# The runtime choice between the split-precision and the full fp32 form of the last MLP stage, in the Tensor, Scalar and Vector programs

A Trainium2 kernel in raw Bass, reviewed for correctness before it was run.

## The reference

~~~python
import numpy as np
import jax
import jax.numpy as jnp
def _softmax(x, axis=-1):
    return jax.nn.softmax(x, axis=axis)
def _gelu(x):
    return jax.nn.gelu(x, approximate=True)
def _silu(x):
    return jax.nn.silu(x)
def _sigmoid(x):
    return jax.nn.sigmoid(x)
def _layernorm(x, axis=-1, eps=1e-05):
    m = jnp.mean(x, axis=axis, keepdims=True)
    v = jnp.var(x, axis=axis, keepdims=True)
    return (x - m) / jnp.sqrt(v + eps)
def _scatter_add(tgt, idx, src, axis=0):
    return tgt.at[idx].add(src)
def _segment_sum(src, seg, n):
    return jax.ops.segment_sum(src, seg, n)
kernel_name = 'mk_flamingo_gated_d2_seqx_r4_4bfe82'
def setup_inputs(seed: int=0):
    np.random.seed(seed)
    _w = jnp.asarray
    def _rec_inputs():
        import jax
        import jax.numpy as jnp
        _rk = jax.random.key(seed)
        x = -0.0003929 + 0.9999 * jax.random.normal(jax.random.fold_in(_rk, 1), (4, 1024, 256), jnp.float32)
        _lenS = 1024 - jax.random.randint(jax.random.fold_in(_rk, 7), (4,), 0, max(1, 1024 // 4) + 1, jnp.int32)
        _lenS2 = 77 - jax.random.randint(jax.random.fold_in(_rk, 8), (4,), 0, max(1, 77 // 4) + 1, jnp.int32)
        _ctx_1024P = jax.random.normal(jax.random.fold_in(_rk, 11), (4, 16, 256), jnp.float32)
        _ctx_1024c = jax.random.dirichlet(jax.random.fold_in(_rk, 511), 0.3 * jnp.ones((16,), jnp.float32), (4, 77))
        _ctx_1024t = jnp.einsum('bsk,bkd->bsd', _ctx_1024c, _ctx_1024P)
        _ctx_1024t = _ctx_1024t * jax.lax.rsqrt(jnp.mean(jnp.square(_ctx_1024t)) + 1e-12) * 0.953939
        ctx_1024 = 4.13588e-05 + 0.999923 * (_ctx_1024t + 0.3 * jax.random.normal(jax.random.fold_in(_rk, 611), (4, 77, 256), jnp.float32))
        _validS = jnp.arange(1024)[None, :] < _lenS[:, None]
        _validS2 = jnp.arange(77)[None, :] < _lenS2[:, None]
        _causal = jnp.tril(jnp.ones((1024, 1024), dtype=bool))
        mask_BxS2_bf0 = jnp.logical_not(jnp.ones((4, 77), dtype=bool))
        _g = jax.random.normal(jax.random.fold_in(_rk, 9001), (2, 2), jnp.float32)
        _g = jnp.sign(_g) * jnp.maximum(jnp.abs(_g), 1.0) + (_g == 0) * 1.0
        g_xattn = _g[0]
        g_ffn = _g[1]
        return (x, ctx_1024, mask_BxS2_bf0, g_xattn, g_ffn)
    x, ctx_1024, mask_BxS2_bf0, g_xattn, g_ffn = _rec_inputs()
    def _L0_xattn_setup():
        import jax, jax.numpy as jnp
        import numpy as np
        H = 256
        B = 8
        L_CHAR = 512
        L_SUB = 256
        def _linear(x, W, b):
            return jnp.einsum('blh,oh->blo', x, W) + b
        def _interp_linear(x, out_len):
            L_in = x.shape[1]
            pos = (jnp.arange(out_len, dtype=x.dtype) + 0.5) * (L_in / out_len) - 0.5
            pos = jnp.clip(pos, 0.0, L_in - 1)
            lo = jnp.floor(pos).astype(jnp.int32)
            hi = jnp.minimum(lo + 1, L_in - 1)
            w = (pos - lo.astype(x.dtype))[None, :, None]
            return x[:, lo] * (1 - w) + x[:, hi] * w
        key = jax.random.key(seed)
        ks = jax.random.split(key, 18)
        s = 0.02
        inp = {'char_emb': jax.random.normal(ks[0], (B, L_CHAR, H), jnp.float32), 'subword_emb': jax.random.normal(ks[1], (B, L_SUB, H), jnp.float32)}
        names = ['Wq_c', 'Wk_s', 'Wv_s', 'Wq_s', 'Wk_c', 'Wv_c']
        for i, n in enumerate(names):
            inp[n] = jax.random.normal(ks[2 + 2 * i], (H, H), jnp.float32) * s
            inp['b' + n[1:]] = jax.random.normal(ks[3 + 2 * i], (H,), jnp.float32) * s
        inp['Wg'] = jax.random.normal(ks[14], (H, 2 * H), jnp.float32) * s
        inp['bg'] = jax.random.normal(ks[15], (H,), jnp.float32) * s
        return inp
    _L0_xattn_all = _L0_xattn_setup()
    _L0_xattn_in = {k: v for k, v in _L0_xattn_all.items() if k in ('Wq_c', 'bq_c', 'Wk_s', 'bk_s', 'Wv_s', 'bv_s', 'Wq_s', 'bq_s', 'Wk_c', 'bk_c', 'Wv_c', 'bv_c', 'Wg', 'bg')}
    del _L0_xattn_all
    def _L0_ffn_setup():
        import jax, jax.numpy as jnp
        import numpy as np
        B, S, D, H, DOUT, E, K = (4, 512, 256, 256, 256, 8, 2)
        key = jax.random.key(seed)
        k1, k2, k3, k4 = jax.random.split(key, 4)
        x = jax.random.normal(k1, (B, S, D), dtype=jnp.float32)
        Wr = jax.random.normal(k2, (D, E), dtype=jnp.float32) * 0.02
        Wi = jax.random.normal(k3, (E, D, H), dtype=jnp.float32) * 0.02
        Wo = jax.random.normal(k4, (E, H, DOUT), dtype=jnp.float32) * 0.02
        return {'x': x, 'Wr': Wr, 'Wi': Wi, 'Wo': Wo}
    _L0_ffn_all = _L0_ffn_setup()
    _L0_ffn_in = {k: v for k, v in _L0_ffn_all.items() if k in ('Wr', 'Wi', 'Wo')}
    del _L0_ffn_all
    def _L1_xattn_setup():
        import jax, jax.numpy as jnp
        import numpy as np
        B, LX, LY, D = (32, 256, 128, 256)
        key = jax.random.key(seed)
        k1, k2, k3, k4 = jax.random.split(key, 4)
        x = jax.random.normal(k1, (B, LX, D), dtype=jnp.float32)
        y = jax.random.normal(k2, (B, LY, D), dtype=jnp.float32)
        y_mask = jnp.zeros((B, LY), dtype=bool)
        W = jax.random.normal(k3, (D, D), dtype=jnp.float32) * (1.0 / np.sqrt(D))
        b = jax.random.normal(k4, (D,), dtype=jnp.float32) * 0.01
        return {'x': x, 'y': y, 'y_mask': y_mask, 'W': W, 'b': b}
    _L1_xattn_all = _L1_xattn_setup()
    _L1_xattn_in = {k: v for k, v in _L1_xattn_all.items() if k in ('W', 'b')}
    del _L1_xattn_all
    def _L1_ffn_setup():
        import jax, jax.numpy as jnp
        import numpy as np
        D_IN, D_HID = (256, 1024)
        def _ternary(key, shape):
            return jax.random.randint(key, shape, -1, 2).astype(jnp.float32)
        def _tlin(x, w, s):
            return jnp.einsum('bsi,oi->bso', x, w) * s
        key = jax.random.key(seed)
        ks = jax.random.split(key, 12)
        inv = lambda fan: 1.0 / np.sqrt(fan).astype(np.float32)
        return {'x': jax.random.normal(ks[0], (4, 512, D_IN), dtype=jnp.float32), 'w1_w': _ternary(ks[1], (D_HID, D_IN)), 'w1_s': jax.random.uniform(ks[2], (D_HID,), dtype=jnp.float32) * inv(D_IN), 'w2_w': _ternary(ks[3], (D_HID, D_IN)), 'w2_s': jax.random.uniform(ks[4], (D_HID,), dtype=jnp.float32) * inv(D_IN), 'h1_w': _ternary(ks[5], (D_HID, D_HID)), 'h1_s': jax.random.uniform(ks[6], (D_HID,), dtype=jnp.float32) * inv(D_HID), 'h2_w': _ternary(ks[7], (D_HID, D_HID)), 'h2_s': jax.random.uniform(ks[8], (D_HID,), dtype=jnp.float32) * inv(D_HID), 'w3_w': _ternary(ks[9], (D_IN, D_HID)), 'w3_s': jax.random.uniform(ks[10], (D_IN,), dtype=jnp.float32) * inv(D_HID)}
    _L1_ffn_all = _L1_ffn_setup()
    _L1_ffn_in = {k: v for k, v in _L1_ffn_all.items() if k in ('w1_w', 'w1_s', 'w2_w', 'w2_s', 'h1_w', 'h1_s', 'h2_w', 'h2_s', 'w3_w', 'w3_s')}
    del _L1_ffn_all
    return {'x': x, 'ctx_1024': ctx_1024, 'mask_BxS2_bf0': mask_BxS2_bf0, 'g_xattn': g_xattn, 'g_ffn': g_ffn, 'L0_xattn_Wq_c': _L0_xattn_in['Wq_c'], 'L0_xattn_bq_c': _L0_xattn_in['bq_c'], 'L0_xattn_Wk_s': _L0_xattn_in['Wk_s'], 'L0_xattn_bk_s': _L0_xattn_in['bk_s'], 'L0_xattn_Wv_s': _L0_xattn_in['Wv_s'], 'L0_xattn_bv_s': _L0_xattn_in['bv_s'], 'L0_xattn_Wq_s': _L0_xattn_in['Wq_s'], 'L0_xattn_bq_s': _L0_xattn_in['bq_s'], 'L0_xattn_Wk_c': _L0_xattn_in['Wk_c'], 'L0_xattn_bk_c': _L0_xattn_in['bk_c'], 'L0_xattn_Wv_c': _L0_xattn_in['Wv_c'], 'L0_xattn_bv_c': _L0_xattn_in['bv_c'], 'L0_xattn_Wg': _L0_xattn_in['Wg'], 'L0_xattn_bg': _L0_xattn_in['bg'], 'L0_ffn_Wr': _L0_ffn_in['Wr'], 'L0_ffn_Wi': _L0_ffn_in['Wi'], 'L0_ffn_Wo': _L0_ffn_in['Wo'], 'L1_xattn_W': _L1_xattn_in['W'], 'L1_xattn_b': _L1_xattn_in['b'], 'L1_ffn_w1_w': _L1_ffn_in['w1_w'], 'L1_ffn_w1_s': _L1_ffn_in['w1_s'], 'L1_ffn_w2_w': _L1_ffn_in['w2_w'], 'L1_ffn_w2_s': _L1_ffn_in['w2_s'], 'L1_ffn_h1_w': _L1_ffn_in['h1_w'], 'L1_ffn_h1_s': _L1_ffn_in['h1_s'], 'L1_ffn_h2_w': _L1_ffn_in['h2_w'], 'L1_ffn_h2_s': _L1_ffn_in['h2_s'], 'L1_ffn_w3_w': _L1_ffn_in['w3_w'], 'L1_ffn_w3_s': _L1_ffn_in['w3_s']}
def reference(x, ctx_1024, mask_BxS2_bf0, g_xattn, g_ffn, L0_xattn_Wq_c, L0_xattn_bq_c, L0_xattn_Wk_s, L0_xattn_bk_s, L0_xattn_Wv_s, L0_xattn_bv_s, L0_xattn_Wq_s, L0_xattn_bq_s, L0_xattn_Wk_c, L0_xattn_bk_c, L0_xattn_Wv_c, L0_xattn_bv_c, L0_xattn_Wg, L0_xattn_bg, L0_ffn_Wr, L0_ffn_Wi, L0_ffn_Wo, L1_xattn_W, L1_xattn_b, L1_ffn_w1_w, L1_ffn_w1_s, L1_ffn_w2_w, L1_ffn_w2_s, L1_ffn_h1_w, L1_ffn_h1_s, L1_ffn_h2_w, L1_ffn_h2_s, L1_ffn_w3_w, L1_ffn_w3_s):
    import jax
    import jax.numpy as jnp
    def _L0_xattn_ref(char_emb, subword_emb, Wq_c, bq_c, Wk_s, bk_s, Wv_s, bv_s, Wq_s, bq_s, Wk_c, bk_c, Wv_c, bv_c, Wg, bg):
        import jax, jax.numpy as jnp
        import numpy as np
        H = 256
        B = 8
        L_CHAR = 512
        L_SUB = 256
        def _linear(x, W, b):
            return jnp.einsum('blh,oh->blo', x, W) + b
        def _interp_linear(x, out_len):
            L_in = x.shape[1]
            pos = (jnp.arange(out_len, dtype=x.dtype) + 0.5) * (L_in / out_len) - 0.5
            pos = jnp.clip(pos, 0.0, L_in - 1)
            lo = jnp.floor(pos).astype(jnp.int32)
            hi = jnp.minimum(lo + 1, L_in - 1)
            w = (pos - lo.astype(x.dtype))[None, :, None]
            return x[:, lo] * (1 - w) + x[:, hi] * w
        h = char_emb.shape[-1]
        scale = 1.0 / jnp.sqrt(jnp.asarray(h, char_emb.dtype))
        Q_char = _linear(char_emb, Wq_c, bq_c)
        K_sub = _linear(subword_emb, Wk_s, bk_s)
        V_sub = _linear(subword_emb, Wv_s, bv_s)
        scores = jnp.einsum('bqh,bkh->bqk', Q_char, K_sub) * scale
        char2sub = jnp.einsum('bqk,bkh->bqh', jax.nn.softmax(scores, axis=-1), V_sub)
        Q_sub = _linear(subword_emb, Wq_s, bq_s)
        K_char = _linear(char_emb, Wk_c, bk_c)
        V_char = _linear(char_emb, Wv_c, bv_c)
        scores2 = jnp.einsum('bqh,bkh->bqk', Q_sub, K_char) * scale
        sub2char = jnp.einsum('bqk,bkh->bqh', jax.nn.softmax(scores2, axis=-1), V_char)
        L_char = char_emb.shape[1]
        if sub2char.shape[1] != L_char:
            sub2char = _interp_linear(sub2char, L_char)
        gate_in = jnp.concatenate([char2sub, sub2char], axis=-1)
        gate = jax.nn.sigmoid(jnp.einsum('blh,oh->blo', gate_in, Wg) + bg)
        return gate * char2sub + (1 - gate) * sub2char
    def _L0_ffn_ref(x, Wr, Wi, Wo):
        import jax, jax.numpy as jnp
        import numpy as np
        B, S, D, H, DOUT, E, K = (4, 512, 256, 256, 256, 8, 2)
        b, s, d = x.shape
        e_cnt, _, h = Wi.shape
        dout = Wo.shape[2]
        xf = x.reshape(-1, d)
        T = xf.shape[0]
        probs = jax.nn.softmax(xf @ Wr, axis=-1)
        topk_p, topk_i = jax.lax.top_k(probs, K)
        mask = topk_i[:, :, None] == jnp.arange(e_cnt)[None, None, :]
        hmix = jnp.zeros((T, K, h), dtype=xf.dtype)
        for e in range(e_cnt):
            he = xf @ Wi[e]
            hmix = hmix + jnp.where(mask[:, :, e][:, :, None], he[:, None, :], 0.0)
        o = jnp.zeros((T, K, dout), dtype=xf.dtype)
        for e in range(e_cnt):
            oe = jnp.einsum('tkh,hd->tkd', hmix, Wo[e])
            o = o + jnp.where(mask[:, :, e][:, :, None], oe, 0.0)
        out = jnp.sum(o * topk_p[:, :, None], axis=1)
        return out.reshape(b, s, dout)
    def _L1_xattn_ref(x, y, y_mask, W, b):
        import jax, jax.numpy as jnp
        import numpy as np
        B, LX, LY, D = (32, 256, 128, 256)
        x_proj = jax.nn.relu(jnp.einsum('bxd,ed->bxe', x, W) + b)
        y_proj = jax.nn.relu(jnp.einsum('byd,ed->bye', y, W) + b)
        scores = jnp.einsum('bxd,byd->bxy', x_proj, y_proj)
        scores = jnp.where(y_mask[:, None, :], -jnp.inf, scores)
        att = jax.nn.softmax(scores, axis=-1)
        return jnp.einsum('bxy,byd->bxd', att, y)
    def _L1_ffn_ref(x, w1_w, w1_s, w2_w, w2_s, h1_w, h1_s, h2_w, h2_s, w3_w, w3_s):
        import jax, jax.numpy as jnp
        import numpy as np
        D_IN, D_HID = (256, 1024)
        def _ternary(key, shape):
            return jax.random.randint(key, shape, -1, 2).astype(jnp.float32)
        def _tlin(x, w, s):
            return jnp.einsum('bsi,oi->bso', x, w) * s
        h = jax.nn.silu(_tlin(x, w1_w, w1_s)) * _tlin(x, w2_w, w2_s)
        h = jax.nn.gelu(_tlin(h, h1_w, h1_s), approximate=False)
        h = jax.nn.gelu(_tlin(h, h2_w, h2_s), approximate=False)
        return _tlin(h, w3_w, w3_s)
    x = x + jnp.tanh(g_xattn[0]) * _L0_xattn_ref(_layernorm(x, axis=-1), ctx_1024, L0_xattn_Wq_c, L0_xattn_bq_c, L0_xattn_Wk_s, L0_xattn_bk_s, L0_xattn_Wv_s, L0_xattn_bv_s, L0_xattn_Wq_s, L0_xattn_bq_s, L0_xattn_Wk_c, L0_xattn_bk_c, L0_xattn_Wv_c, L0_xattn_bv_c, L0_xattn_Wg, L0_xattn_bg)
    x = x + jnp.tanh(g_ffn[0]) * _L0_ffn_ref(_layernorm(x, axis=-1), L0_ffn_Wr, L0_ffn_Wi, L0_ffn_Wo)
    x = x + jnp.tanh(g_xattn[1]) * _L1_xattn_ref(_layernorm(x, axis=-1), ctx_1024, mask_BxS2_bf0, L1_xattn_W, L1_xattn_b)
    x = x + jnp.tanh(g_ffn[1]) * _L1_ffn_ref(_layernorm(x, axis=-1), L1_ffn_w1_w, L1_ffn_w1_s, L1_ffn_w2_w, L1_ffn_w2_s, L1_ffn_h1_w, L1_ffn_h1_s, L1_ffn_h2_w, L1_ffn_h2_s, L1_ffn_w3_w, L1_ffn_w3_s)
    return x
_drawn_inputs = setup_inputs
def setup_inputs(seed=0):
    import zlib
    import numpy as np
    out = dict(_drawn_inputs(seed))
    spreads = {'g_ffn': (-1.0, 0.2)}
    factors = {}
    for name, (base, spread) in spreads.items():
        noise = np.random.default_rng([zlib.crc32(name.encode()), seed]).standard_normal(out[name].shape)
        drawn = base * np.exp(spread * noise) if base else spread * noise
        out[name] = jnp.asarray(drawn.astype(out[name].dtype))
    for name, factor in factors.items():
        out[name] = (out[name] * factor).astype(out[name].dtype)
    return out
~~~

## The kernel before

This version passed the check below.

Parts that the change does not touch are left out, as marked.

~~~python
from contextlib import ExitStack
import numpy as np
import concourse.bass as bass
from concourse import mybir
F32 = mybir.dt.float32
F32R = mybir.dt.float32r
BF16 = mybir.dt.bfloat16
I32 = mybir.dt.int32
U8 = mybir.dt.uint8
U16 = mybir.dt.uint16
ALU = mybir.AluOpType
ACT = mybir.ActivationFunctionType
X = mybir.AxisListType.X
P = 128
B, S, D, L = 4, 1024, 256, 77
KC = D // P
JT = S // P
NT = B * JT
G = 4
NG = NT // G
GN = G * P
E = 8
HID = 1024
HC = HID // P
BL = B * L
NW = (2 * KC + 2 * HC) * HID + HC * D
SLICE = 2048
REST_SLICES = (NW - HC * HID) // SLICE
NCHECK = NW // SLICE
EPS = 1e-5
FAR = -3.0e38
TAKEN = 3.0e38
SCALE = float(D) ** -0.5
LP = 96
COLS = ["bk_s", "bq_s", "bv_s", "bv_c", "bq_c", "bk_c", "b1"]
ROWS = ["bv_s", "bg", "bv_c"]
REST = ["w1", "w2", "w3", "h1"]
AW = ["Wk_sT", "Wq_sT", "Wv_sT", "W1T", "Wq_c", "Wk_c", "Wv_cT", "WgT0", "WgT1"]
EXPERTS_AFTER = {0: (0, 1), 1: (2, 3), 2: (4, 5), 3: (6,), 4: (7,)}
TILE_BEFORE = (0, 1, 4, 5, 6, 8, 8, 9)
XUPD_A = NT
STATS_A = 2 * B + B
UP_A = NT
def program(nc, d):
    ctx = ExitStack()
    with ctx:
# ... lines 47 to 58 left out
        def sem(name):
            return ctx.enter_context(nc.semaphore(name))
# ... lines 61 to 87 left out
        KT = place("weights", "keys_T", [P, KC, BL])
        QT = place("weights", "queries_T", [P, KC, BL])
        VV = place("weights", "values_and_gate", [LP, B, 2 * D])
        IT = place("weights", "interpolation_T", [LP, S])
# ... lines 92 to 105 left out
        SS = place("weights", "sub2char_and_gate", [LP, B, 2 * D])
# ... lines 107 to 130 left out
        VT = place("work", "values_T", [P, KC, BL])
# ... lines 132 to 165 left out
        EC = place("work", "probs_c", [P, G, L], at=aw_at)
        PT = place("work", "probs_c_T", [LP, GN])
# ... lines 168 to 190 left out
        ps = ctx.enter_context(nc.psum_tensor("psum", [P, 8, 512], F32))
# ... lines 192 to 334 left out
        def _(sp):
# ... lines 336 to 362 left out
            sp.dma_start(mlp_f["h2"], d["h2"]).then_inc(h2_in, 16)
            with sp.Fori(0, NG) as n:
                sp.wait_ge(xupd, XUPD_A + G + n * G)
                src = x[:, bass.ds(n * G, G), :]
# ... lines 367 to 369 left out
        N_SMALL = 9 * 16
        N_FIRST = 4
        @block.tensor
        def _(pe):
# ... lines 374 to 517 left out
            pe.wait_ge(zero_ready, 4)
            with pe.Fori(1, B) as c:
                weave(c, a_sum, steps)
                pe.wait_ge(dif_r, c * JT)
# ... lines 522 to 616 left out
                        a_sum(B - 1, i // 2)
                    for step in steps.get(i, ()):
                        step()
            b_turn(0, 0, range(G), None)
            b_route_T(0, 0)
            b_route(0)
            bc_pass(0, 0, None, None, None, True)
            pe.wait_ge(dif_r, NT)
            with pe.Fori(0, NG // 2 - 1) as i:
                bc_pass(2 * i + 1, 1, 2 * i, i, 2 * i, True)
                bc_pass(2 * i + 2, 0, 2 * i + 1, i, 2 * i + 1, True)
            bc_pass(NG - 1, 1, NG - 2, B - 1, NG - 2, False)
            def stage_d(short):
                if short:
                    w = mlp_r
                    xT, ha, hb = (xdT_h, xdT_l), (ha_h, ha_l), (hb_h, hb_l)
                else:
                    w = mlp_f
                    xT, ha, hb = (xdT_f,), (ha_f,), (hb_f,)
                def product(o, stationary, moving, last_k, n_k, k):
                    parts = [(a, b) for a in stationary for b in moving]
                    for i, (a, b) in enumerate(parts):
                        last = mm(o, a, b, start=(k == 0 and i == 0), stop=(k == n_k - 1 and i == len(parts) - 1))
                    return last
                def turn(n):
                    for j in range(G):
                        pe.wait_ge(xn_r, 2 * NT + 1 + j + G * n)
                        pe.wait_ge(xT_r, 2 * NT - 1 + j + G * n)
                        transposes(xd[:, j, :], j % 2, tp)
                def hidden_ready(n, layer, k):
                    if short:
                        pe.wait_ge(lo_r, 3 * HC * n + HC * layer + k + 1)
                    elif layer == 0:
                        pe.wait_ge(h_r, HC * n + k + 1)
                    else:
                        pe.wait_ge(g_r, 2 * HC * n + HC * (layer - 1) + k + 1)
                def group(n, ahead, first=False):
                    chain = {0: lambda: c_turn(NG - 1, NG - 1), 1: lambda: c_project(NG - 1),
                             2: lambda: c_scores_T(NG - 1, B - 1), 3: lambda: c_scores(NG - 1),
                             5: lambda: c_probs_T(NG - 1), 7: lambda: c_attend(NG - 1, B - 1, None)}
                    pe.wait_ge(xT_r, 2 * NT + G + G * n)
                    if first:
                        pe.wait_ge(y_free, 4 * NT + 4)
                    for c in range(HC):
                        a = d_bank(c, first)
                        if c >= 2:
                            pe.wait_ge(h_r, HC * n + c - 1)
                        elif not first:
                            pe.wait_ge(up_r, UP_A + G * n - 2 + 2 * c)
                        for name, bank in (("w1", a), ("w2", a + 1)):
                            for k in range(KC):
                                last = product(ps[:, bank, :], [w[name][:, k, c * P:(c + 1) * P]],
                                               [t[:, k, :] for t in xT], None, KC, k)
                        last.then_inc(d1_ps, 1)
                        if first and c in chain:
                            chain[c]()
                    if first:
                        pe.wait_ge(h_r, HC)
                    for layer, (name, src) in enumerate((("h1", ha), ("h2", hb))):
                        if short and layer:
                            pe.wait_ge(h2_rd, n_h2 // SLICE)
                        for c in range(HC):
                            q = 2 * HC * n + HC * layer + c
                            if layer or c >= 2:
                                pe.wait_ge(g_r, q - 1)
                            for k in range(HC):
                                if c == 0:
                                    hidden_ready(n, layer, k)
                                last = product(ps[:, 6 + c % 2, :], [w[name][:, k, c * P:(c + 1) * P]],
                                               [t[:, k, :] for t in src], None, HC, k)
                            last.then_inc(d2_ps, 1)
                    if first:
                        pe.wait_ge(xupc, 1 + NT)
                    for j in range(G):
                        if j == 2 and ahead:
                            turn(n + 1)
                        for k in range(HC):
                            if j == 0:
                                hidden_ready(n, 2, k)
                            last = product(ps[:, 2 + j, 0:D], [t[:, k, j * P:(j + 1) * P] for t in ha],
                                           [w["w3"][:, k, :]], None, HC, k)
                        last.then_inc(d4_ps, 1)
                pe.wait_ge(xupc, 1 + G * (NG - 1))
                turn(0)
                group(0, True, first=True)
                with pe.Fori(1, NG - 1) as n:
                    group(n, True)
                group(NG - 1, False)
            pe.wait_ge(fl_r, 1)
            long = pe.value_load(flag[:].bitcast(I32))
            with pe.If(long == 0):
                stage_d(True)
            with pe.Else():
                pe.wait_ge(again_in, 16 * (len(REST) + 1))
                stage_d(False)
        @block.scalar
        def _(act):
            act.dma_start(aw[:, 0:1], d["aw"][:, 0:1]).then_inc(aw0_in, 16)
            act.dma_start(aw[:, 1:N_FIRST], d["aw"][:, 1:N_FIRST]).then_inc(aw1_in, 16)
            act.dma_start(aw[:, N_FIRST:], d["aw"][:, N_FIRST:]).then_inc(aw2_in, 16)
            act.dma_start(IT[:], d["interp"]).then_inc(it_in, 16)
            act.wait_ge(small_in, N_SMALL)
            act.activation(gt[:], graw[:], ACT.Tanh).then_inc(gate_ready, 1)
            for m in range(KC):
                act.wait_ge(proj, 7 + m)
                act.activation(ypT[:, m, :], ps[:, 6 + m, 0:BL], ACT.Relu, bias=col("b1", m)).then_inc(proj_s, 1)
            def expert(e):
                act.wait_ge(ex_ps, e + 1)
                act.activation(wexp_h[:, :, e * D:(e + 1) * D],
                               ps[:, e % 4, :].rearrange("p (m c) -> p m c", m=KC), ACT.Copy).then_inc(ex_h, 1)
            def a_turn(c, q):
                for j in range(q * G, (q + 1) * G):
                    act.wait_ge(tp, c * JT + (j + 1))
                    act.activation(xnT[:, :, j * P:(j + 1) * P],
                                   ps[:, 4 + j % 2, 0:D].rearrange("p (k c) -> p k c", k=KC), ACT.Copy
                                   ).then_inc(xT_r, 1)
            def a_scores_T(c):
                for h in range(2):
                    act.wait_ge(s1_ps, 2 * c + h + 1)
                    act.activation(s1s[:, h * 512:(h + 1) * 512], ps[0:L, 4 + h, :], ACT.Identity,
                                   bias=c1b[:, 0:1]).then_inc(s1_s, 1)
            def a_exp_back(c):
                act.wait_ge(s2_b, c + 1)
                for h in range(2):
                    act.activation(P2[:, h * 512:(h + 1) * 512], ps[0:L, 6 + h, :], ACT.Exp, bias=mx2[:, 2:3],
                                   scale=1.0, accum_out=rs2[:, h:h + 1]).then_inc(p2_r, 1)
            def a_exp(c):
                for j in range(JT):
                    if j % G == 0:
                        act.wait_ge(nm_r, 2 * c + (j // G + 1))
                    act.activation(E1[:, j, :], ps[:, 4 + j // G, (j % G) * L:(j % G + 1) * L], ACT.Exp,
                                   bias=nm1[:, j:j + 1], scale=1.0, accum_out=rs1[:, j:j + 1]).then_inc(e1_r, 1)
            def a_probs_T(c):
                for q in range(2):
                    act.wait_ge(p1t_ps, 2 * c + (q + 1))
                    act.activation(P1T[0:L, q * GN:(q + 1) * GN], ps[0:L, 4 + q, :], ACT.Copy).then_inc(p1t_v, 1)
            def a_sum(b, j):
                q = j % 2
                act.wait_ge(fin, b * JT + (j + 1))
                if j >= 2:
                    act.wait_ge(up_r, b * JT + (j - 1))
                first, second = sum_banks(b, j)
                act.activation(ssb[:, q, :], ps[:, second, 0:D], ACT.Copy).then_inc(ss_r, 1)
                act.activation(th[:, q, :], ps[:, first, D:2 * D], ACT.Tanh, scale=0.5).then_inc(th_r, 1)
            def nothing(c):
                pass
            steps = [lambda c: a_turn(c, 0), lambda c: a_turn(c, 1), nothing, a_scores_T, a_exp_back,
                     a_exp, nothing, nothing, nothing, a_probs_T, nothing]
            for k, f in enumerate(steps):
                if k == 9:
                    act.wait_ge(zero_ready, 4)
                f(0)
                for e in EXPERTS_AFTER.get(k, ()):
                    expert(e)
            with act.Fori(1, B) as c:
                weave(c, a_sum, steps)
            def examine(raw, column, before):
                low = raw.bitcast(U16).rearrange("p (n h) -> p n h", h=2)[:, :, 0:1]
                act.activation(dump[:], low.rearrange("p n o -> p (n o)"), ACT.Copy,
                               accum_out=lowsum[:, bass.ds(column, 1)]).then_inc(ck_r, 1)
                act.wait_ge(ck_r, before + 1)
            def rest_slice(i, before):
                part = slice(i * SLICE, (i + 1) * SLICE) if isinstance(i, int) else bass.ds(i * SLICE, SLICE)
                examine(rest_raw[:, part], i, before)
                act.activation(rest_round[:, part], rest_raw[:, part], ACT.Copy).then_inc(rd_r, 1)
            def h2_slice(i, before):
                act.wait_ge(part_in, 16 * i + 16)
                examine(h2_part[:], REST_SLICES + i, before)
            def b_high(g, s, tiles):
                for j in tiles:
                    act.wait_ge(tp, NT + 1 + j + G * g)
                    act.activation(xTh[:, s, :, j * P:(j + 1) * P],
                                   ps[:, j % 2, 0:D].rearrange("p (k c) -> p k c", k=KC), ACT.Copy
                                   ).then_inc(xh_r, 1)
            def b_logits(g):
                act.wait_ge(rt_ps, g + 1)
                act.activation(lgT[:], ps[0:E, 0, :], ACT.Copy).then_inc(rt_s, 1)
            def b_exp(g):
                act.wait_ge(lg_r, g + 1)
                act.activation(pex[:], lsub[:], ACT.Exp).then_inc(ee_r, 1)
            def c_turn(c):
# ... lines 798 to 811 left out
                for j in range(G):
                    act.activation(EC[:, j, :], ps[:, 3, j * L:(j + 1) * L], ACT.Exp, bias=nmc[:, j:j + 1],
                                   scale=1.0).then_inc(ec_r, 1)
            def c_probs_T(c):
                act.wait_ge(pt_ps, c + 1)
                act.activation(PT[0:L, :], ps[0:L, 2, :], ACT.Copy).then_inc(pt_r, 1)
            def bc_pass(g, s, c, b):
                if g is not None:
                    b_high(g, s, range(G))
                if c is not None:
                    c_turn(c)
                if g is not None:
                    b_logits(g)
                if c is not None:
                    c_project(c)
                    c_scores_T(c, b)
                    c_exp(c)
                    c_probs_T(c)
                if g is not None:
                    b_exp(g)
            bc_pass(0, 0, None, None)
            a_sum(B - 1, 0)
            b_high(1, 1, (0, 1))
            a_sum(B - 1, 1)
            b_high(1, 1, (2, 3))
            a_sum(B - 1, 2)
            b_logits(1)
            for j in (3, 4, 5):
                a_sum(B - 1, j)
            b_exp(1)
            a_sum(B - 1, 6)
            a_sum(B - 1, 7)
            act.wait_ge(zero_ready, 5)
            with act.Fori(0, NG // 2 - 1) as i:
                bc_pass(2 * i + 2, 0, 2 * i, i)
                h2_slice(i, 3 * i)
                bc_pass(2 * i + 3, 1, 2 * i + 1, i)
                act.wait_ge(rest_in, 16 * len(REST))
                rest_slice(2 * i, 3 * i + 1)
                rest_slice(2 * i + 1, 3 * i + 2)
            h2_slice(n_h2 // SLICE - 1, NCHECK - 2)
            rest_slice(REST_SLICES - 1, NCHECK - 1)
            c_turn(NG - 2)
            act.wait_ge(fl_ps, 1)
            act.activation(flag[:], ps[0:1, 1, 0:1], ACT.Copy).then_inc(fl_r, 1)
            c_project(NG - 2)
            c_scores_T(NG - 2, B - 1)
            c_exp(NG - 2)
            c_probs_T(NG - 2)
            def stage_d(short):
                def turn(n):
                    for j in range(G):
                        act.wait_ge(tp, 2 * NT + 1 + j + G * n)
                        dst, done = (xdT_h, xh_r) if short else (xdT_f, xT_r)
                        act.activation(dst[:, :, j * P:(j + 1) * P],
                                       ps[:, j % 2, 0:D].rearrange("p (k c) -> p k c", k=KC), ACT.Copy
                                       ).then_inc(done, 1)
                def high(c, full, part, ready, count):
                    if short:
                        act.wait_ge(ready, count)
                        act.activation(part[:, c, :], full[:, c, :], ACT.Copy).then_inc(hi_r, 1)
                def group(n, ahead, first=False):
                    chain = {0: lambda: c_turn(NG - 1), 1: lambda: c_project(NG - 1),
                             2: lambda: c_scores_T(NG - 1, B - 1), 4: lambda: c_exp(NG - 1),
                             6: lambda: c_probs_T(NG - 1)}
                    for c in range(HC):
                        act.wait_ge(d1_ps, HC * n + c + 1)
                        act.activation(ha_f[:, c, :], ps[:, d_bank(c, first), :], ACT.Silu,
                                       scale=sc1[:, 0, c:c + 1]).then_inc(sil_r, 1)
                        if first and c in chain:
                            chain[c]()
                        if c >= 1:
                            high(c - 1, ha_f, ha_h, h_r, HC * n + c)
                    high(HC - 1, ha_f, ha_h, h_r, HC * n + HC)
                    for layer, (full, part) in enumerate(((hb_f, hb_h), (ha_f, ha_h))):
                        for c in range(HC):
                            q = 2 * HC * n + HC * layer + c + 1
                            act.wait_ge(d2_ps, q)
                            act.activation(full[:, c, :], ps[:, 6 + c % 2, :], ACT.Gelu,
                                           scale=sc1[:, 2 + layer, c:c + 1]).then_inc(g_r, 1)
                            high(c, full, part, g_r, q)
                    if ahead:
                        turn(n + 1)
                turn(0)
                group(0, True, first=True)
                with act.Fori(1, NG - 1) as n:
                    group(n, True)
                group(NG - 1, False)
            act.wait_ge(fl_r, 1)
            long = act.value_load(flag[:].bitcast(I32))
            with act.If(long == 0):
                stage_d(True)
            with act.Else():
                act.wait_ge(rd_r, REST_SLICES)
                act.wait_ge(h2_rd, n_h2 // SLICE)
                for n in REST + ["h2"]:
                    act.dma_start(mlp_f[n], d[n]).then_inc(again_in, 16)
                stage_d(False)
        @block.vector
        def _(dve):
            st = Steps(dve, dstep)
            def wait_alone(s, value):
                if not isinstance(value, int):
                    dve.compute_val(value)
                dve.wait_ge(const_ready, 3)
                dve.wait_ge(s, value)
            def steps_alone():
                wait_alone(st.s, st.start + st.n)
            def measure(tile, k):
                st.mark(dve.bn_stats(stat[:, k, :], of(x, tile)))
            def aggregate(t0, n, k, done):
                steps_alone()
                for j in range(n):
                    st.mark(dve.bn_aggr(agg[:, k + j, :], stat[:, k + j, :]))
                steps_alone()
                dve.tensor_copy(mv[:, bass.ds(t0, n), :], agg[:, k:k + n, :]).then_inc(done, 1)
            def normalise(tile, dst, done=xn_r):
                dve.tensor_scalar(dst, of(x, tile), mv[:, bass.ds(tile, 1), 0:1].rearrange("p o c -> p (o c)"),
                                  rstd[:, bass.ds(tile, 1)], ALU.subtract, ALU.mult).then_inc(done, 1)
            dve.memset(eps_t[:], EPS).then_inc(const_ready, 1)
            dve.memset(half_t[:], -0.5).then_inc(const_ready, 1)
            dve.memset(onec[:], 1.0).then_inc(const_ready, 1)
            dve.memset(lowsum[:], 0.0).then_inc(xupc, 1)
            dve.memset(VV[64:LP], 0.0).then_inc(zero_ready, 1)
            dve.memset(yk[64:LP], 0.0).then_inc(zero_ready, 1)
            dve.wait_ge(zero_ready, 2)
            dve.wait_ge(small_in, N_SMALL)
            dve.wait_ge(gate_ready, 1)
            st.link(dve.tensor_scalar(gh[:], gt[:, 0:1], 0.5, None, ALU.mult))
            for n in ("bv_s", "bv_c"):
                st.link(dve.tensor_scalar(row(n), row(n), gh[0:L, 0:1], None, ALU.mult))
            st.link(dve.tensor_scalar(sc3[:], sc3[:], gt[:, 3:4], None, ALU.mult))
            st.link(dve.tensor_scalar(keep[:], maskT[:], -1.0, 1.0, ALU.mult, ALU.add))
            st.mark(dve.tensor_scalar(mcol[:], maskT[:], FAR, None, ALU.mult))
            for b in range(B):
                st.mark(dve.tensor_scalar(yk[0:L, b, 0:D], ctxr[:, b, :], keep[:, b:b + 1], gt[0:L, 1:2],
                                          ALU.mult, ALU.mult))
                st.mark(dve.tensor_copy(yk[0:L, b, D:D + 1], keep[:, b:b + 1]))
            for n, (dst, bias) in enumerate(((KT, "bk_s"), (QT, "bq_s"), (VT, "bv_s"))):
                for m in range(KC):
                    dve.wait_ge(proj, 2 * n + m + 1)
                    dve.tensor_scalar(dst[:, m, :], ps[:, 2 * n + m, 0:BL], col(bias, m), None, ALU.add
                                      ).then_inc(proj_v, 1)
            def batch_stats(b):
                dve.wait_ge(x_in[b], 16)
                for j in range(JT):
                    measure(b * JT + j, j)
                aggregate(b * JT, JT, 0, stats)
            batch_stats(0)
            for n, dst in enumerate((A1, A2)):
                for m in range(KC):
                    dve.wait_ge(map_ps, 2 * n + m + 1)
                    dve.tensor_scalar(dst[:, m, :], ps[:, 2 * n + m, 0:BL], SCALE, None, ALU.mult).then_inc(map_v, 1)
            for n, (bank, dst) in enumerate(((4, c1), (5, c2))):
                dve.wait_ge(map_ps, 5 + n)
                dve.tensor_scalar(dst[:], ps[0:L, bank, 0:B], SCALE, None, ALU.mult).then_inc(map_v, 1)
            for b in range(B):
                dve.wait_ge(val_ps, b + 1)
                dve.scalar_tensor_tensor(VV[0:L, b, 0:D], ps[0:L, 6 + b % 2, 0:D], gh[0:L, 0:1], row("bv_s"),
                                         ALU.mult, ALU.add).then_inc(val_v, 1)
                dve.tensor_tensor(VV[0:L, b, D:2 * D], ps[0:L, 6 + b % 2, D:2 * D], row("bg"), ALU.add
                                  ).then_inc(val_v, 1)
            def expert(e):
                dve.wait_ge(ex_h, e + 1)
                dve.tensor_tensor(wexp_l[:, :, e * D:(e + 1) * D], ps[:, e % 4, :].rearrange("p (m c) -> p m c", m=KC),
                                  wexp_h[:, :, e * D:(e + 1) * D].bitcast(F32), ALU.subtract).then_inc(ex_l, 1)
            dve.wait_ge(map_v, 6)
            def a_start(c):
                st.mark(dve.tensor_copy(c1b[:], c1[:, bass.ds(c, 1)]))
                st.wait()
                dve.tensor_copy(A1b[:], A1[:, :, bass.ds(c * L, L)]).then_inc(map_b, 1)
                dve.tensor_copy(A2b[:], A2[:, :, bass.ds(c * L, L)]).then_inc(map_b, 1)
                for j in range(JT):
                    normalise(c * JT + j, xn[:, j, :])
            def a_max_back(c):
                dve.wait_ge(s2_ps, c + 1)
                st.link(dve.tensor_reduce(mx2[:, 0:1], ps[0:L, 6:8, :], mybir.AxisListType.XY, ALU.max))
                st.link(dve.tensor_scalar(mx2[:, 1:2], mx2[:, 0:1], c2[:, bass.ds(c, 1)], None, ALU.add))
                dve.tensor_tensor(mx2[:, 2:3], c2[:, bass.ds(c, 1)], mx2[:, 1:2], ALU.subtract).then_inc(s2_b, 1)
            def a_max(c):
                for q in range(2):
# ... lines 993 to 1064 left out
            weave(1, a_sum, steps)
            with dve.Fori(2, B) as c:
                st.enter(c - 2, A_STEPS)
                a_start(c)
# ... lines 1069 to 1171 left out
                        steps[1].append(lambda: c_batch(b))
                    steps[4].append(lambda: c_max(c))
                    steps[6].append(lambda: c_update(c))
                if not ahead:
                    steps[1].append(check_weights)
                steps[3].append(lambda: b_measure(g, 0))
                if c_before is not None:
                    steps[3].append(lambda: c_stats(c_before))
                for m in range(G * E // 4):
                    if c is None:
                        a_sum(B - 1, m)
                    b_add(g, s, m)
                    for step in steps[m]:
                        step()
            dve.memset(PT[64:LP], 0.0).then_inc(zero_ready, 1)
            dve.wait_ge(zero_ready, 5)
            b_route(0, 0)
            bc_pass(0, 0, None, None, True, None)
            a_sum_end(B - 1)
            dve.wait_ge(inv, INV_A)
            bc_pass(1, 1, 0, 0, True, None)
            bc_pass(2, 0, 1, None, True, 0)
            with dve.Fori(1, NG // 2 - 1) as i:
                st.enter(i - 1, BC_STEPS)
                bc_pass(2 * i + 1, 1, 2 * i, i, True, 2 * i - 1)
                bc_pass(2 * i + 2, 0, 2 * i + 1, None, True, 2 * i)
            st.leave(NG // 2 - 2)
            bc_pass(NG - 1, 1, NG - 2, B - 1, False, NG - 3)
            def stage_d(short):
                def norm(n):
                    for j in range(G):
                        normalise(G * n + j, xd[:, j, :])
                def low_turn(n):
                    if short:
                        for j in range(G):
                            dve.wait_ge(xh_r, NT + G * n + j + 1)
                            t = slice(j * P, (j + 1) * P)
                            dve.tensor_tensor(xdT_l[:, :, t], ps[:, j % 2, 0:D].rearrange("p (k c) -> p k c", k=KC),
                                              xdT_h[:, :, t].bitcast(F32), ALU.subtract).then_inc(xT_r, 1)
                def low(c, full, part, rest, n_high):
                    if short:
                        dve.wait_ge(hi_r, n_high)
                        dve.tensor_tensor(rest[:, c, :], full[:, c, :], part[:, c, :].bitcast(F32), ALU.subtract
                                          ).then_inc(lo_r, 1)
                def update(n, j):
                    dve.wait_ge(d4_ps, G * n + j + 1)
                    dve.wait_ge(xupd, XUPD_A - 1 + j + G * n)
                    dve.tensor_tensor(ud[:, j % 2, :], ps[:, 2 + j, 0:D], sc3[:], ALU.mult).then_inc(up_r, 1)
                def group(n, ahead, first=False):
                    chain = {3: lambda: c_max(NG - 1)}
                    for c in range(HC):
                        dve.wait_ge(sil_r, HC * n + c + 1)
                        dve.scalar_tensor_tensor(ha_f[:, c, :], ps[:, d_bank(c, first) + 1, :], sc1[:, 1, c:c + 1],
                                                 ha_f[:, c, :], ALU.mult, ALU.mult).then_inc(h_r, 1)
                        if c:
                            low(c - 1, ha_f, ha_h, ha_l, 3 * HC * n + c)
                        if first and c in chain:
                            chain[c]()
                    low(HC - 1, ha_f, ha_h, ha_l, 3 * HC * n + HC)
                    if first:
                        c_update(NG - 1)
                        c_stats(NG - 1)
                        dve.wait_ge(inv_c, NG)
                    for layer, (full, part, rest) in enumerate(((hb_f, hb_h, hb_l), (ha_f, ha_h, ha_l))):
                        for c in range(HC):
                            low(c, full, part, rest, 3 * HC * n + HC * (layer + 1) + c + 1)
                    if ahead:
                        dve.wait_ge(d2_ps, 2 * HC * n + 2 * HC)
                        norm(n + 1)
                    update(n, 0)
                    update(n, 1)
                    if ahead:
                        low_turn(n + 1)
                    update(n, 2)
                    update(n, 3)
                norm(0)
                low_turn(0)
                b_end(NG - 1)
                dve.wait_ge(tp, 2 * NT + G)
                c_norm(NG - 1)
                c_stats(NG - 2)
                group(0, True, first=True)
                with dve.Fori(1, NG - 1) as n:
                    group(n, True)
                group(NG - 1, False)
            dve.wait_ge(inv_c, 1)
            dve.wait_ge(tpc, NT - G)
            steps_before = st.n
            dve.wait_ge(fl_r, 1)
            long = dve.value_load(flag[:].bitcast(I32))
            with dve.If(long == 0):
                stage_d(True)
            st.n = steps_before
            with dve.Else():
                stage_d(False)
        @block.gpsimd
        def _(pool):
            st = Steps(pool, pstep)
            def invert(t0, n, n_stats, ready=stats, done=inv):
                pool.wait_ge(ready, n_stats)
                v = mv[:, bass.ds(t0, n), 1:2].rearrange("p t o -> p (t o)")
                st.link(pool.tensor_tensor(veps[:, bass.ds(t0, n)], v, eps_t[:, 0:n], ALU.add))
                pool.tensor_tensor(rstd[:, bass.ds(t0, n)], veps[:, bass.ds(t0, n)], half_t[:, 0:n], ALU.pow
                                   ).then_inc(done, 1)
            pool.wait_ge(const_ready, 3)
            for b in range(B):
                invert(b * JT, JT, b + 1)
            pool.wait_ge(ex_ps, E)
            pool.wait_ge(inv, B)
            pool.memset(P1T[64:LP], 0.0).then_inc(zero_ready, 1)
            pool.wait_ge(zero_ready, 3)
            pool.memset(SS[64:LP], 0.0).then_inc(zero_ready, 1)
            pool.wait_ge(zero_ready, 4)
            with pool.Fori(0, B) as b:
                st.enter(b, 2)
                for j in range(JT):
                    pool.wait_ge(up_r, b * JT + (j + 1))
                    xt = of(x, b * JT + j)
                    pool.tensor_tensor(xt, xt, u1[:, j % 2, :], ALU.add).then_inc(xupd, 1)
                    if j == JT - 2:
                        invert(b * JT, G, 2 * b + B + 1)
                invert(b * JT + G, G, 2 * b + B + 2)
            st.leave(B)
            invert(0, G, STATS_A + 1)
            invert(G, G, STATS_A + 2)
            with pool.Fori(2, NG) as g:
                st.enter(g - 2, 2)
                invert(G * (g - 2), G, g - 1, stats_c, inv_c)
                invert(G * g, G, STATS_A + 1 + g)
            st.leave(NG - 2)
            invert(NT - 2 * G, G, NG - 1, stats_c, inv_c)
            pool.wait_ge(h2_in, 16)
            for i in range(n_h2 // SLICE):
                part = slice(i * SLICE, (i + 1) * SLICE)
                pool.tensor_copy(h2_round[:, part], h2_raw[:, part]).then_inc(h2_rd, 1)
            invert(NT - G, G, NG, stats_c, inv_c)
            with pool.Fori(0, NG) as n:
                for j in range(G):
                    pool.wait_ge(up_r, UP_A + 1 + G * n + j)
                    xt = of(x, G * n + j)
                    pool.tensor_tensor(xt, xt, ud[:, j % 2, :], ALU.add).then_inc(xupd, 1)
INV_A = B + 2 * B
A_STEPS = 1 + 2 + 2 + 2 + JT + JT + JT
BC_STEPS = 2 * (1 + G + 1 + G + 5 + G * E // 2 + 2 * G + 1 + 2 * G) + 1
def interpolation():
    pos = (np.arange(S, dtype=np.float32) + np.float32(0.5)) * np.float32(L / S) - np.float32(0.5)
    pos = np.clip(pos, np.float32(0), np.float32(L - 1))
    lo = np.floor(pos).astype(np.int32)
    hi = np.minimum(lo + 1, L - 1)
    w = (pos - lo.astype(np.float32)).astype(np.float32)
    m = np.zeros((LP, S), np.float32)
    np.add.at(m, (lo, np.arange(S)), 1 - w)
    np.add.at(m, (hi, np.arange(S)), w)
    return np.ascontiguousarray(m.reshape(LP, P, JT).transpose(0, 2, 1).reshape(LP, S))
def kernel(**inputs):
    import concourse.bacc as bacc
    from concourse.bass_utils import run_bass_kernel_spmd as run
    a = {k: np.asarray(v) for k, v in inputs.items()}
    def chunks(w):
        return np.ascontiguousarray(w.reshape(-1, P, w.shape[-1]).transpose(1, 0, 2))
    def column(v):
        return np.ascontiguousarray(v.reshape(-1, P).T)
    pre = "L0_xattn_"
    wg = a[pre + "Wg"]
    weights = {"Wk_sT": a[pre + "Wk_s"].T, "Wq_sT": a[pre + "Wq_s"].T, "Wv_sT": a[pre + "Wv_s"].T,
               "Wq_c": a[pre + "Wq_c"], "Wk_c": a[pre + "Wk_c"], "Wv_cT": a[pre + "Wv_c"].T,
               "WgT0": wg[:, :D].T, "WgT1": wg[:, D:].T, "W1T": a["L1_xattn_W"].T}
    vectors = {n: a[pre + n] for n in COLS[:-1] + ["bg"]} | {"b1": a["L1_xattn_b"]}
    mask = a["mask_BxS2_bf0"]
    ctxt = a["ctx_1024"]
    f = "L1_ffn_"
    arrays = {
        "x": a["x"],
        "aw": np.stack([chunks(weights[n]) for n in AW], 1),
        "ctxT": chunks(ctxt.reshape(B * L, D).T),
        "ctx": np.ascontiguousarray(ctxt.transpose(1, 0, 2)),
        "cols": np.stack([column(vectors[n]) for n in COLS], 1),
        "rows": np.stack([vectors[n] for n in ROWS]),
        "ident": np.eye(P, dtype=np.float32),
        "maskT": np.ascontiguousarray(mask.T),
        "Wr": chunks(a["L0_ffn_Wr"]),
# ... lines 1353 to 1362 left out
    d = {n: nc.dram_tensor("in_" + n, v.shape, mybir.dt.from_np(v.dtype), kind="ExternalInput").ap()
         for n, v in arrays.items()}
    d["out"] = nc.dram_tensor("out", (NG, P, G, D), F32, kind="ExternalOutput").ap()
# ... lines 1366 to 1370 left out
~~~

## The change

The kernel sums the low halves of the MLP weights into a flag. Each of the three compute engines loads that flag and picks one of two forms of stage D: rounded weights with split activations, or plain fp32 with the weights loaded again. This version compares the flag with 7 instead of 0 on all three engines, so that the given weights go through the fp32 form. The result should be the same output, computed by the general path.

~~~diff
--- before.py
+++ after.py
@@ -703,9 +703,9 @@
                     group(n, True)
                 group(NG - 1, False)
             pe.wait_ge(fl_r, 1)
             long = pe.value_load(flag[:].bitcast(I32))
-            with pe.If(long == 0):
+            with pe.If(long == 7):
                 stage_d(True)
             with pe.Else():
                 pe.wait_ge(again_in, 16 * (len(REST) + 1))
                 stage_d(False)
@@ -898,9 +898,9 @@
                     group(n, True)
                 group(NG - 1, False)
             act.wait_ge(fl_r, 1)
             long = act.value_load(flag[:].bitcast(I32))
-            with act.If(long == 0):
+            with act.If(long == 7):
                 stage_d(True)
             with act.Else():
                 act.wait_ge(rd_r, REST_SLICES)
                 act.wait_ge(h2_rd, n_h2 // SLICE)
@@ -1258,9 +1258,9 @@
             dve.wait_ge(tpc, NT - G)
             steps_before = st.n
             dve.wait_ge(fl_r, 1)
             long = dve.value_load(flag[:].bitcast(I32))
-            with dve.If(long == 0):
+            with dve.If(long == 7):
                 stage_d(True)
             st.n = steps_before
             with dve.Else():
                 stage_d(False)
~~~

## The check

The check is the build for the chip, then a run in the instruction-level simulator with its race detector on. The run must end, and the outputs must be finite and agree with the reference within bounds. The ways it can end:

A. it passes
B. a data race: two accesses to the same memory (SBUF, PSUM or DRAM) that nothing orders, a PSUM bank conflict among them
C. a semaphore race: a wait that different increments can meet, or an increment or clear that is not ordered with a wait and can change what the wait sees
D. deadlock or hang: instructions wait on each other for ever, whether the build finds the cycle, the simulator stops, or the run times out
E. NaN or inf turns up in an output or on the way
F. wrong values: finite, but they differ from the reference by more than the check allows
G. a read of memory that was never written or still holds another tile's data, or an access out of bounds
H. the build refuses the kernel: no space, an operand or instruction that the hardware rules do not allow, or a check of the builder such as low-precision accumulation
I. the chip stops the program with an error

## The review, before the run

**Which branch runs.** The `w*_w` and `h*_w` weights are ternary, so their low 16 bits are zero. `lowsum` and the flag are then 0.0, and its bits are integer 0. `long == 7` is false on `pe`, `act` and `dve` alike, so all three take `Else` and agree. Everything before the branch is unchanged. Both branches were already built in the passing version, so a build refusal is unlikely. What is new is that `stage_d(False)` and its reload now execute.

**Safe inside `stage_d(False)`, once running**
- `xT_r`: ACT's `turn` increments it in place of DVE's `low_turn`. PE waits `2 * NT - 1 + j + G * n`, which is exactly the evacuation of tile j-2 from bank `j % 2`.
- `hidden_ready`: `h_r` at `HC*n+k+1`, then `g_r` at `2*HC*n+HC*(layer-1)+k+1`. These match one increment per chunk.
- `ha_f` and `hb_f` are read directly by PE. ACT overwrites them only after a later `d1_ps` or `d2_ps`, and PE finishes matmuls in order.
- `ud` and `x`: `xupd >= XUPD_A - 1 + j + G * n` frees slot `j % 2`. The counts do not depend on `short`.
- Reload against old users: `rd_r >= REST_SLICES` (7) and `h2_rd >= 4` cover the in-place rounding. `again_in` is awaited at its full total, 16·5 = 80.
- `st.n = steps_before` restores DVE's step count for the second branch.

**Least trusted: what the reload waits for.** In `Else`, ACT runs `act.wait_ge(h2_rd, n_h2 // SLICE)`, i.e. 4, before issuing any of the five DMAs. PE runs `pe.wait_ge(again_in, 16 * (len(REST) + 1))` before any of stage D, so before `turn(0)`.

`h2_rd` is incremented only by Pool's `h2_round` copies. In Pool's in-order program they stand after `invert(NT - 2 * G, G, NG - 1, stats_c, inv_c)`, which waits `stats_c >= 7`.

The `c_stats` calls on DVE before the branch can be counted from the last argument of `bc_pass`. `bc_pass(2, …, 0)` gives c_stats(0). The loop with i = 1, 2 gives 1, 2, 3, 4. `bc_pass(NG - 1, …, NG - 3)` gives 5. That is six. Pool's loop waits `g - 1` for group `g - 2`, so each call is worth one increment, and `stats_c` stands at 6.

The seventh is `c_stats(NG - 2)` inside `stage_d`, after `dve.wait_ge(tp, 2 * NT + G)`. Stages A and B bring `tp` to 2·NT = 64: ACT's `a_turn` waits run up to NT, and `b_high` waits run from NT+1 to 2·NT. The target of 68 needs the four transposes of PE's stage-D `turn(0)`.

The chain closes:
- ACT waits for `h2_rd` = 4, from Pool.
- Pool waits for `stats_c` = 7, from DVE.
- DVE waits for `tp` = 68, from PE.
- PE waits for `again_in` = 80, from ACT's DMAs, which are not issued.

No other instruction feeds these semaphores. SP's output loop waits on `xupd` and stays stuck too.

The short branch avoids this. PE does `turn(0)` at once and asks for `h2_rd` only at layer 1 of the first group, long after DVE has passed `tp` and done `c_stats(NG - 2)`. The earlier passing run therefore says nothing about this order.

**Could something fail sooner?** Between the branch and the stall, DVE runs `norm(0)` and `b_end(NG - 1)`, both also in the short path. ACT and PE do nothing new. There is no fresh unordered access, unwritten read or non-finite value on the way. Numerics are never reached; fp32 would be at least as accurate as the split form.

**A repair** would put Pool's `h2` copies before the invert that needs `stats_c` = 7. Alternatively, PE could run `turn(0)` before waiting for `again_in`.

A 3%, B 1%, C 1%, D 92%, E 0.5%, F 1%, G 0.5%, H 0.5%, I 0.5%

Forecast: D

## The result

The version deadlocked.

~~~text
DeadlockException: Deadlock detected!
simulate(): machine quiescent with 13 timeline(s) still parked — deadlock:
  core 0 I-3001: parked on SemWait { wait: SyncWait { sync_type: semaphore, id: 113, ant_name: Some("mlp_weights_loaded_again"), wait_mode: sem_ge_imm, wait_value: Some(80), wait_reg: None }, receive_overhead_ns: 12 }
  core 0 I-4769: parked on SemWait { wait: SyncWait { sync_type: semaphore, id: 193, ant_name: Some("mlp_h2_slice_rounded"), wait_mode: sem_ge_imm, wait_value: Some(4), wait_reg: None }, receive_overhead_ns: 4 }
  core 0 I-8074: parked on SemWait { wait: SyncWait { sync_type: semaphore, id: 133, ant_name: Some("x_transposed_in_psum"), wait_mode: sem_ge_imm, wait_value: Some(68), wait_reg: None }, receive_overhead_ns: 11 }
  core 0 I-8571: parked on SemWait { wait: SyncWait { sync_type: semaphore, id: 188, ant_name: Some("ln_stats_c_ready"), wait_mode: sem_ge_imm, wait_value: Some(7), wait_reg: None }, receive_overhead_ns: 35 }
  core 0 I-8573: parked on DeviceAcquire { device: Engine { engine: Pool, component: WAIT_STAGE }, role: OTHER, parts: DeviceParts { mask: 65535, mode: 0 } }
  core 0 I-8575: parked on DeviceAcquire { device: Engine { engine: Pool, component: WAIT_STAGE }, role: OTHER, parts: DeviceParts { mask: 65535, mode: 0 } }
  core 0 I-8576: parked on DeviceAcquire { device: Engine { engine: Pool, component: WAIT_STAGE }, role: OTHER, parts: DeviceParts { mask: 65535, mode: 0 } }
  core 0 I-8577: parked on DeviceAcquire { device: Engine { engine: Pool, component: WAIT_STAGE }, role: OTHER, parts: DeviceParts { mask: 65535, mode: 0 } }
  core 0 I-8578: parked on DeviceAcquire { device: Engine { engine: Pool, component: WAIT_STAGE }, role: OTHER, parts: DeviceParts { mask: 65535, mode: 0 } }
  core 0 I-8580: parked on DeviceAcquire { device: Engine { engine: Pool, component: WAIT_STAGE }, role: OTHER, parts: DeviceParts { mask: 65535, mode: 0 } }
  core 0 I-8582: parked on DeviceAcquire { device: Engine { engine: Pool, component: WAIT_STAGE }, role: OTHER, parts: DeviceParts { mask: 65535, mode: 0 } }
  core 0 I-8584: parked on DeviceAcquire { device: Engine { engine: Pool, component: WAIT_STAGE }, role: OTHER, parts: DeviceParts { mask: 65535, mode: 0 } }
  core 0 I-8655: parked on SemWait { wait: SyncWait { sync_type: semaphore, id: 135, ant_name: Some("x_updated"), wait_mode: sem_ge_reg, wait_value: None, wait_reg: Some("SP_tmp_199") }, receive_overhead_ns: 0 }
  Core 0: PL waits for DVE, DVE waits for PE, PE waits for ACT, ACT waits for PL.
  The program has branches, so an instruction said to be still to come may never run.
[cut]
~~~

## The repair

A later version passed the same check. Against the failing version:

~~~diff
--- before.py
+++ after.py
@@ -1293,24 +1293,24 @@
                 invert(b * JT + G, G, 2 * b + B + 2)
             st.leave(B)
             invert(0, G, STATS_A + 1)
             invert(G, G, STATS_A + 2)
             with pool.Fori(2, NG) as g:
                 st.enter(g - 2, 2)
                 invert(G * (g - 2), G, g - 1, stats_c, inv_c)
                 invert(G * g, G, STATS_A + 1 + g)
             st.leave(NG - 2)
-            invert(NT - 2 * G, G, NG - 1, stats_c, inv_c)
             pool.wait_ge(h2_in, 16)
             for i in range(n_h2 // SLICE):
                 part = slice(i * SLICE, (i + 1) * SLICE)
                 pool.tensor_copy(h2_round[:, part], h2_raw[:, part]).then_inc(h2_rd, 1)
-            invert(NT - G, G, NG, stats_c, inv_c)
+            for c in (NG - 2, NG - 1):
+                invert(G * c, G, c + 1, stats_c, inv_c)
             with pool.Fori(0, NG) as n:
                 for j in range(G):
                     pool.wait_ge(up_r, UP_A + 1 + G * n + j)
                     xt = of(x, G * n + j)
                     pool.tensor_tensor(xt, xt, ud[:, j % 2, :], ALU.add).then_inc(xupd, 1)
 INV_A = B + 2 * B
 A_STEPS = 1 + 2 + 2 + 2 + JT + JT + JT
 BC_STEPS = 2 * (1 + G + 1 + G + 5 + G * E // 2 + 2 * G + 1 + 2 * G) + 1
 def interpolation():
~~~

## Which parts matter

Each of these was run through the same check:

- only the part of the repair at lines 1302 to 1302 (from `invert(NT - 2 * G, G, NG - 1, stats_c, inv_c)`) of the failing version: deadlocked, as before
- only the part of the repair at lines 1307 to 1307 (from `invert(NT - G, G, NG, stats_c, inv_c)`) of the failing version: deadlocked, as before

## Why

**Which path ran.** The change alters only the comparison that picks the branch. The earlier version took the short form with `long == 0`. With `long == 7`, all three engines take `Else`. The message confirms it for PE: `mlp_weights_loaded_again`, value 80, is the wait `pe.wait_ge(again_in, 16 * (len(REST) + 1))`, which stands only in `Else`. The ordering fault was already in the old code, in a branch that the flag did not select.

**The cycle.** In each engine's code order, the wait comes before the work that another engine needs.
- PE: the wait for `again_in` 80 stands before `stage_d(False)`, whose `turn(0)` issues the four transposes that raise `tp` from 2·NT = 64 to 68.
- ACT: `act.wait_ge(h2_rd, n_h2 // SLICE)`, value 4, stands before the five DMAs that raise `again_in` by 16 each.
- Pool: `invert(NT - 2 * G, G, NG - 1, stats_c, inv_c)` waits for `stats_c` 7 and stands before the four copies that raise `h2_rd`.
- DVE: `dve.wait_ge(tp, 2 * NT + G)`, value 68, stands before `c_stats(NG - 2)`, the seventh. The `bc_pass` calls before the branch give groups 0 to 5, so six.

So PE waits for ACT, ACT for Pool, Pool for DVE and DVE for PE. The tool prints the same ring and the values 80, 4, 7 and 68. The Pool instructions parked on `WAIT_STAGE` queue behind the blocked one, and SP waits on `x_updated` as a consequence.

In the short form PE reaches `turn(0)` without `again_in` and asks for `h2_rd` only at the `h2` layer, so DVE gets past `tp` first.

**The repair.** It deletes the `invert` for group NG-2 before the copies and puts it back after them, in `for c in (NG - 2, NG - 1)`. Of `stats_c`, the copies then need no more than the six increments already made; they still wait for `h2_in`. `h2_rd` can reach 4 while DVE is still waiting, so the ring is cut at Pool. This is a cure: no wait is dropped, and the four copies and the two inversions all remain. The comparisons with 7 are untouched, so the passing run used the fp32 form.

**The parts.** Both were needed.
- With only the second part, the old `invert` stays in front of the copies and the ring is unchanged.
- With only the first, that ring is cut, but group NG-2 is never inverted. `inv_c` gets six increments from the loop and at most one more, so `dve.wait_ge(inv_c, NG)` cannot reach 8.

Both runs deadlocked. Their messages are not shown, so both accounts rest on reading the code.

**Not settled.** No run shows the repaired Pool order with the short form. The body of `c_stats` is left out, so one increment per call is inferred from Pool's waits.

## On a chip

Yes: all four waits are ordinary semaphore waits in in-order programs, so by the code the kernel would hang on a chip as it does here. The Trainium skill's page "Debugging Trainium Hangs" names an unsatisfiable set of semaphore waits as a cause of hangs at kernel level. By the same reading, the earlier version would hang whenever its flag is nonzero.

## The review in hindsight

The forecast was right. What decided it was taking `Else` as code that the earlier passing run had not executed, then following ACT's `h2_rd` wait into Pool's program order. There, counting the `c_stats` calls before the branch gave six against a required seven. The four links and their values match the tool's message, and the first repair it offered is the one that passed.

There is one real flaw, in the second repair offered: "PE could run `turn(0)` before waiting for `again_in`." That does not break the ring by itself. At j = 2, `turn(0)` waits on `pe.wait_ge(xT_r, 2 * NT - 1 + j + G * n)`, value 65. In the fp32 form the 65th `xT_r` comes from ACT's own `turn(0)`, where `done` is `xT_r`, and that stands behind ACT's wait for `h2_rd`. PE would issue two transposes, `tp` would stop at 66, and DVE would still be short of 68. This is by reading; not run. The review had itself noted that ACT's `turn` increments `xT_r` in this form, so the check was within reach.

## What to carry to other kernels

When a change makes a run take a branch that earlier passing runs did not take, treat everything in that branch as new code, including its waits on engines that do not branch. For each wait at the branch's entry, find the increment in the other engine's program order and list every wait that stands before it, until each chain ends in work already done or returns to a wait already listed. Test a proposed reordering the same way: here removing the early step without putting it back later still deadlocked.
